# A change to a kernel

A Trainium2 kernel in Tile for eight cores. Each change is traced through the code before it is run; then its result is given, and at the end why.

## The reference

~~~python
import numpy as np
import jax
import jax.numpy as jnp
def _softmax(x, axis=-1):
    return jax.nn.softmax(x, axis=axis)
def _gelu(x):
    return jax.nn.gelu(x, approximate=True)
def _silu(x):
    return jax.nn.silu(x)
def _sigmoid(x):
    return jax.nn.sigmoid(x)
def _layernorm(x, axis=-1, eps=1e-05):
    m = jnp.mean(x, axis=axis, keepdims=True)
    v = jnp.var(x, axis=axis, keepdims=True)
    return (x - m) / jnp.sqrt(v + eps)
def _scatter_add(tgt, idx, src, axis=0):
    return tgt.at[idx].add(src)
def _segment_sum(src, seg, n):
    return jax.ops.segment_sum(src, seg, n)
kernel_name = 'mk_adaln_d1_jaxref_r8_846b46'
def setup_float32(seed: int=0):
    np.random.seed(seed)
    _w = jnp.asarray
    def _L0_attn_setup():
        import jax, jax.numpy as jnp
        import numpy as np
        N_FILTERS = 128
        N_HEADS = 16
        key = jax.random.key(0)
        k1, k2, k3 = jax.random.split(key, 3)
        x = jax.random.normal(k1, (8, 128, N_FILTERS), dtype=jnp.float32)
        w_qkv = jax.random.normal(k2, (N_FILTERS, N_FILTERS * 3), dtype=jnp.float32) * (0.02 / N_FILTERS) ** 0.5
        w_out = jax.random.normal(k3, (N_FILTERS, N_FILTERS), dtype=jnp.float32) * (0.02 / N_FILTERS) ** 0.5
        return {'x': x, 'w_qkv': w_qkv, 'w_out': w_out}
    _L0_attn_in = _L0_attn_setup()
    def _L0_ffn_setup():
        import jax, jax.numpy as jnp
        import numpy as np
        TOP_K = 2
        EPS = 1e-20
        def _moe(x, w_router, w_gate, w_up, w_down):
            B, S, D = x.shape
            E = w_router.shape[1]
            xf = x.reshape(-1, D)
            T = xf.shape[0]
            scores = jax.nn.softmax(xf @ w_router, axis=-1)
            topk_w, topk_idx = jax.lax.top_k(scores, TOP_K)
            topk_w = topk_w / (jnp.sum(topk_w, axis=-1, keepdims=True) + EPS)
            comb = jnp.zeros((T, E), dtype=xf.dtype).at[jnp.arange(T)[:, None], topk_idx].set(topk_w)
            g = jnp.einsum('td,edh->eth', xf, w_gate)
            u = jnp.einsum('td,edh->eth', xf, w_up)
            h = jax.nn.silu(g) * u
            out_e = jnp.einsum('eth,ehd->etd', h, w_down)
            y = jnp.einsum('etd,te->td', out_e, comb)
            return y.reshape(B, S, D)
        key = jax.random.key(0)
        ks = jax.random.split(key, 5)
        B, S, D, E, H = (2, 256, 128, 8, 176)
        sd = 1.0 / np.sqrt(D)
        sh = 1.0 / np.sqrt(H)
        return {'x': jax.random.normal(ks[0], (B, S, D), dtype=jnp.float32), 'w_router': jax.random.normal(ks[1], (D, E), dtype=jnp.float32) * sd, 'w_gate': jax.random.normal(ks[2], (E, D, H), dtype=jnp.float32) * sd, 'w_up': jax.random.normal(ks[3], (E, D, H), dtype=jnp.float32) * sd, 'w_down': jax.random.normal(ks[4], (E, H, D), dtype=jnp.float32) * sh}
    _L0_ffn_in = _L0_ffn_setup()
    _L0_c = _w((lambda *s: np.random.randn(*s).astype(np.float32) * 0.05)(8, 128))
    _L0_wmod = _w((lambda *s: np.random.randn(*s).astype(np.float32) * 0.05)(128, 6 * 128) * 128 ** (-0.5))
    _d = {'L0_attn_x': _L0_attn_in['x'], 'L0_attn_w_qkv': _L0_attn_in['w_qkv'], 'L0_attn_w_out': _L0_attn_in['w_out'], 'L0_ffn_w_router': _L0_ffn_in['w_router'], 'L0_ffn_w_gate': _L0_ffn_in['w_gate'], 'L0_ffn_w_up': _L0_ffn_in['w_up'], 'L0_ffn_w_down': _L0_ffn_in['w_down'], 'L0_c': _L0_c, 'L0_wmod': _L0_wmod}
    _x0 = _d['L0_attn_x']
    _d['L0_attn_x'] = jax.random.normal(jax.random.fold_in(jax.random.key(0), 1), (8, 512, 128), dtype=_x0.dtype)
    del _x0
    return _d
def reference_float32(L0_attn_x, L0_attn_w_qkv, L0_attn_w_out, L0_ffn_w_router, L0_ffn_w_gate, L0_ffn_w_up, L0_ffn_w_down, L0_c, L0_wmod):
    def _L0_attn_ref(x, w_qkv, w_out):
        import jax, jax.numpy as jnp
        import numpy as np
        N_FILTERS = 128
        N_HEADS = 16
        b, n, c = x.shape
        h = N_HEADS
        d = c // h
        qkv = jnp.einsum('bnc,ce->bne', x, w_qkv)
        q, k, v = jnp.split(qkv, 3, axis=-1)
        to_heads = lambda t: t.reshape(b, n, h, d).transpose(0, 2, 1, 3)
        q, k, v = (to_heads(q), to_heads(k), to_heads(v))
        scale = jnp.sqrt(jnp.asarray(c, jnp.float32))
        attn = jnp.einsum('bhnd,bhmd->bhnm', q, k) / scale
        attn = jax.nn.softmax(attn, axis=-1)
        out = jnp.einsum('bhnm,bhmd->bhnd', attn, v)
        out = out.transpose(0, 2, 1, 3).reshape(b, n, c)
        return jnp.einsum('bnc,co->bno', out, w_out)
    def _L0_ffn_ref(x, w_router, w_gate, w_up, w_down):
        import jax, jax.numpy as jnp
        import numpy as np
        TOP_K = 2
        EPS = 1e-20
        def _moe(x, w_router, w_gate, w_up, w_down):
            B, S, D = x.shape
            E = w_router.shape[1]
            xf = x.reshape(-1, D)
            T = xf.shape[0]
            scores = jax.nn.softmax(xf @ w_router, axis=-1)
            topk_w, topk_idx = jax.lax.top_k(scores, TOP_K)
            topk_w = topk_w / (jnp.sum(topk_w, axis=-1, keepdims=True) + EPS)
            comb = jnp.zeros((T, E), dtype=xf.dtype).at[jnp.arange(T)[:, None], topk_idx].set(topk_w)
            g = jnp.einsum('td,edh->eth', xf, w_gate)
            u = jnp.einsum('td,edh->eth', xf, w_up)
            h = jax.nn.silu(g) * u
            out_e = jnp.einsum('eth,ehd->etd', h, w_down)
            y = jnp.einsum('etd,te->td', out_e, comb)
            return y.reshape(B, S, D)
        return _moe(x, w_router, w_gate, w_up, w_down)
    x = L0_attn_x
    mod = (_silu(L0_c) @ L0_wmod).reshape(L0_c.shape[0], 6, 1, -1)
    sa, ca, ga, sb, cb, gb = (mod[:, 0], mod[:, 1], mod[:, 2], mod[:, 3], mod[:, 4], mod[:, 5])
    ga = (2 * (ga >= 0) - 1) * jnp.maximum(jnp.abs(ga), 0.25)
    gb = (2 * (gb >= 0) - 1) * jnp.maximum(jnp.abs(gb), 0.25)
    h = _layernorm(x, axis=-1) * (1 + ca) + sa
    x = x + ga * _L0_attn_ref(h, L0_attn_w_qkv, L0_attn_w_out)
    h = _layernorm(x, axis=-1) * (1 + cb) + sb
    x = x + gb * _L0_ffn_ref(h, L0_ffn_w_router, L0_ffn_w_gate, L0_ffn_w_up, L0_ffn_w_down)
    return x
_drawn_inputs = setup_float32
def setup_float32(seed=0):
    import zlib
    import numpy as np
    out = dict(_drawn_inputs(seed))
    spreads = {}
    factors = {'L0_attn_w_qkv': 22.25, 'L0_attn_w_out': 22.821}
    for name, (base, spread) in spreads.items():
        noise = np.random.default_rng([zlib.crc32(name.encode()), seed]).standard_normal(out[name].shape)
        drawn = base * np.exp(spread * noise) if base else spread * noise
        out[name] = jnp.asarray(drawn.astype(out[name].dtype))
    for name, factor in factors.items():
        out[name] = (out[name] * factor).astype(out[name].dtype)
    return out
def setup_inputs():
    return {k: jnp.asarray(v).astype(jnp.bfloat16) for k, v in setup_float32(0).items()}
def reference(**inputs):
    out = reference_float32(**{k: v.astype(jnp.float32) for k, v in inputs.items()})
    return jax.tree.map(lambda v: v.astype(jnp.bfloat16), out)
~~~

## The kernel

This version passes the check below. Parts that the changes do not touch are left out, as marked.

~~~python
from contextlib import ExitStack
import concourse.bass as bass
from concourse import mybir
from concourse.kernels.custom_comms.operand import get_peer_info
from concourse.libnrt import PhysicalAddress, logical_to_physical_core_id
F32 = mybir.dt.float32
BF16 = mybir.dt.bfloat16
ACT = mybir.ActivationFunctionType
OP = mybir.AluOpType
PSUM = bass.MemoryType.PSUM
N = 512
D = 128
H = 16
E = 8
HID = 176
NJ = E * HID // 128
EPS = 1e-5
SCALE = 128.0 ** -0.5
LIMIT = (60.0 / SCALE) ** 2
def input_shard_spec():
    mesh = ("core_a", "core_b", "hbm")
    return {"L0_attn_x": (mesh, None, None), "L0_c": (mesh, None)}
def pieces():
    out = []
    for j in range(NJ):
        lo, hi = j * 128, (j + 1) * 128
        for e in range(lo // HID, (hi - 1) // HID + 1):
            a, b = max(lo, e * HID), min(hi, (e + 1) * HID)
            out.append((j, e, a - lo, b - lo, a - e * HID, b - e * HID))
    return out
CHUNKS = ((0, 0, 128), (1, 0, 128), (2, 0, 128), (3, 0, 128))
SHIPS = ((0, 3), (3, 4))
PATIENCE = 0.1
SPRIO = 4
SPREAD = 2
HOP = {("PE", "PE"): 0.02, ("PE", "DVE"): 0.197, ("PE", "ACT"): 0.2, ("DVE", "PE"): 0.17, ("DVE", "DVE"): 0.127,
       ("DVE", "ACT"): 0.2, ("DVE", "POOL"): 0.14, ("ACT", "PE"): 0.175, ("ACT", "DVE"): 0.152, ("ACT", "ACT"): 0.2,
       ("ACT", "POOL"): 0.15, ("POOL", "DVE"): 0.12, ("POOL", "PE"): 0.2, ("POOL", "ACT"): 0.15, ("POOL", "POOL"): 0.1}
class Op:
    def __init__(self, eng, dur, deps, emit, prio, takes=False, shared=False):
        self.eng, self.dur, self.deps, self.emit, self.prio, self.takes = eng, dur, deps, emit, prio, takes
        self.shared = shared
        self.start = self.end = None
        self.freed_by = None
def order_ops(ops, slots):
    free = dict.fromkeys(("PE", "ACT", "DVE", "POOL"), 0.0)
    touched = {}
    left, taken, done = list(ops), [], []
    def ready(op):
        deps = op.deps
        if op.takes and len(taken) >= slots:
            deps = deps + [taken[-slots].freed_by]
        if op.shared:
            deps = deps + [o for e, o in touched.items() if e != op.eng]
        if any(d.end is None for d in deps):
            return None
        return max([0.0] + [d.end + HOP[d.eng, op.eng] for d in deps])
    while left:
        best = {}
        for op in left:
            r = ready(op)
            if r is None:
                continue
            best.setdefault(op.eng, []).append((max(r, free[op.eng]), op))
        picks = []
        for eng, cands in best.items():
            t0 = min(t for t, _ in cands)
            t, op = min(((t, op) for t, op in cands if t <= t0 + (PATIENCE if op.prio < 1 else 0.03)),
                        key=lambda c: (c[1].prio, c[0]))
            small = [(u, o) for u, o in cands if u + o.dur <= t + 0.03]
            picks.append(min(small, key=lambda c: (c[1].prio, c[0])) if small else (t, op))
        t, op = min(picks, key=lambda c: c[0])
        op.start, op.end = t, t + op.dur
        free[op.eng] = op.end
        if op.takes:
            taken.append(op)
        if op.shared:
            touched[op.eng] = op
        left.remove(op)
        done.append(op)
    return done
def kernel(tc, ins, outs):
    nc = tc.nc
    x_d, c_d = ins["L0_attn_x"], ins["L0_c"]
    out = outs[0]
    with ExitStack() as st:
        cp = st.enter_context(tc.tile_pool(name="const", bufs=1))
        wk = st.enter_context(tc.tile_pool(name="work", bufs=4))
        pp = st.enter_context(tc.tile_pool(name="probs", bufs=3))
        ps_s = st.enter_context(tc.tile_pool(name="ps_s", bufs=2, space=PSUM))
        ps_av = st.enter_context(tc.tile_pool(name="ps_av", bufs=1, space=PSUM))
        ps_m = st.enter_context(tc.tile_pool(name="ps_m", bufs=3, space=PSUM))
        xs = cp.tile([128, 4, D], BF16, name="xs")
        nc.sync.dma_start(out=xs[:], in_=x_d[0].rearrange("(p j) d -> p j d", p=128))
        cT = cp.tile([128, 1], BF16, name="cT")
        nc.scalar.dma_start(out=cT[:], in_=c_d[:, :].rearrange("o k -> k o"))
        x2 = cp.tile([64, D], BF16, name="x2")
        wmod = cp.tile([128, 6 * D], BF16, name="wmod")
        nc.scalar.dma_start(out=wmod[:], in_=ins["L0_wmod"][:, :])
        wqkv = cp.tile([128, 3 * D], BF16, name="wqkv")
        nc.sync.dma_start(out=wqkv[:], in_=ins["L0_attn_w_qkv"][:, :])
        wo = cp.tile([128, D], BF16, name="wo")
        nc.sync.dma_start(out=wo[:], in_=ins["L0_attn_w_out"][:, :])
        wr = cp.tile([128, E], BF16, name="wr")
        nc.sync.dma_start(out=wr[:], in_=ins["L0_ffn_w_router"][:, :])
        wg = cp.tile([128, E, HID], BF16, name="wg")
        nc.sync.dma_start(out=wg[:], in_=ins["L0_ffn_w_gate"].rearrange("e d h -> d e h"))
        wu = cp.tile([128, E, HID], BF16, name="wu")
        nc.sync.dma_start(out=wu[:], in_=ins["L0_ffn_w_up"].rearrange("e d h -> d e h"))
        ET = mybir.EngineType
        st.enter_context(tc.manual_schedule(engines={ET.PE, ET.Activation, ET.DVE, ET.Pool}))
        nc.sync.dma_start(out=x2[:], in_=x_d[0].rearrange("(p j) d -> p j d", p=128)[64:128, 3, :])
        junk = cp.tile([128, 512], BF16, name="junk")
        nc.vector.memset(junk[:], 0.0)
        ident = cp.tile([128, 128], BF16, name="ident")
# ... lines 116 to 118 left out
        nhalf = cp.tile([128, 4], F32, name="nhalf")
        nc.gpsimd.memset(nhalf[:], -0.5)
        mask = cp.tile([128, 8], F32, name="mask")
# ... lines 122 to 126 left out
        ind = cp.tile([128, 8], F32, name="ind")
# ... lines 128 to 130 left out
        blk = cp.tile([64, 32], BF16, name="blk")
        nc.gpsimd.memset(blk[:], 0.0)
        nc.gpsimd.tensor_copy(out=blk[:, 0:8], in_=mask[0:64, :])
        P = pieces()
        qT = cp.tile([128, 2, N], BF16, name="qT")
        nc.vector.memset(qT[64:128], 0.0)
        kT = cp.tile([128, 2, N], BF16, name="kT")
        nc.vector.memset(kT[64:128], 0.0)
        wd = cp.tile([128, len(P), D], BF16, name="wd")
# ... lines 140 to 142 left out
        vt = cp.tile([128, 4, H, 9], BF16, name="vt")
        tc_ = cp.tile([128, 1], F32, name="tc_")
        nc.scalar.activation(out=tc_[:], in_=cT[:], func=ACT.Tanh, scale=0.5)
        ch = cp.tile([128, 1], F32, name="ch")
        nc.gpsimd.tensor_scalar(out=ch[:], in0=cT[:], scalar1=0.5, scalar2=None, op0=OP.mult)
        s1 = cp.tile([128, 128], BF16, name="s1")
        nc.scalar.activation(out=s1[:], in_=tc_[:].to_broadcast([128, 128]), func=ACT.Identity, scale=ch[:], bias=ch[:])
        warm = ps_s.tile([128, 512], F32, tag="s", name="warm")
        for i in range(7):
            nc.tensor.matmul(warm[:], lhsT=junk[:, 0:128], rhs=junk[:], start=True, stop=True)
        pmod = ps_m.tile([128, 512], F32, tag="m", name="pmod")
# ... lines 154 to 160 left out
        st1 = cp.tile([128, 4, 6], F32, name="st1")
        mv1 = cp.tile([128, 4, 2], F32, name="mv1")
        ve1 = cp.tile([128, 4], F32, name="ve1")
        rs1 = cp.tile([128, 4], F32, name="rs1")
# ... lines 165 to 172 left out
        xn = cp.tile([128, 4, D], BF16, name="xn1")
        ptr = [ps_m.tile([128, 256], BF16, tag="m", name="ptr") for _ in range(2)]
        modT = cp.tile([128, 6], F32, name="modT")
        m1 = cp.tile([128, 6], F32, name="m1")
# ... lines 177 to 185 left out
        pm = cp.tile([128, 256], F32, name="pm")
        nc.scalar.copy(out=pm[:], in_=pmod[:, 128:384])
        hT = cp.tile([128, N], BF16, name="hT")
# ... lines 189 to 192 left out
        km = cp.tile([128, H, N], BF16, name="km")
        def mask_k(h):
            nc.vector.tensor_scalar(out=km[:, h, :], in0=kT[:, h // 8, :], scalar1=mask[:, h % 8:h % 8 + 1],
                                    scalar2=ind[:, h % 8:h % 8 + 1], op0=OP.mult, op1=OP.add)
        def project_qk(base, hf, name):
            t = ps_m.tile([128, 512], F32, tag="m", name=name)
            nc.tensor.matmul(t[0:64, :], lhsT=wqkv[:, base + hf * 64:base + (hf + 1) * 64], rhs=hT[:], start=True, stop=True)
            return t
# ... lines 201 to 206 left out
        pv = ps_m.tile([128, 512], F32, tag="m", name="pv")
# ... lines 208 to 215 left out
        C = 128
        HG = 2
        NG = H // HG
        NC = N // C
        wgf = wg[:].rearrange("p e h -> p (e h)")
        wuf = wu[:].rearrange("p e h -> p (e h)")
        gab = cp.tile([128, 256], F32, name="gab")
        sgn = cp.tile([128, 256], F32, name="sgn")
        wog = cp.tile([128, D], BF16, name="wog")
        gbh = cp.tile([128, 128], F32, name="gbh")
        wdg = cp.tile([128, len(P), D], BF16, name="wdg")
        sg, avs = {}, {}
        bank = ps_av.tile([128, 512], F32, name="bank")
        groups = [(ci, g) for ci, (_, _, n) in enumerate(CHUNKS) for g in range(H * n // 256)]
        def scores(G, s=None):
            ci, g = groups[G]
            tj, p0, n = CHUNKS[ci]
            hg = 256 // n
            if s is None:
                s = ps_s.tile([128, hg, 4, n], F32, tag="s", name="s")
            for i in range(hg):
                h = g * hg + i
                for kb in range(4):
                    nc.tensor.matmul(s[:, i, kb, :], lhsT=km[:, h, kb * 128:(kb + 1) * 128],
                                     rhs=qT[:, h // 8, tj * 128 + p0:tj * 128 + p0 + n], start=True, stop=True)
            sg[G] = s
        def probs(G, p=None):
            n = CHUNKS[groups[G][0]][2]
            p = p or pp.tile([128, 256 // n, 4, n], BF16, tag="p", name="p")
            nc.scalar.activation(out=p[:], in_=sg[G][:], func=ACT.Exp, scale=SCALE)
            sg[G] = p
        def values(G):
            ci, g = groups[G]
            n = CHUNKS[ci][2]
            hg = 256 // n
            if g == 0:
                avs[ci] = bank[0:n, 0:H * 9].rearrange("p (h e) -> p h e", h=H)
            for i in range(hg):
                h = g * hg + i
                for kb in range(4):
                    nc.tensor.matmul(avs[ci][:, h, :], lhsT=sg[G][:, i, kb, :], rhs=vt[:, kb, h, :],
                                     start=(kb == 0), stop=(kb == 3))
        sq = cp.tile([64, 2, 2, N], BF16, name="sq")
        safe = cp.tile([1, 1], mybir.dt.int32, name="safe")
        def square(i, hf):
            src = (qT, kT)[i]
            nc.gpsimd.tensor_tensor(out=sq[:, i, hf, :], in0=src[0:64, hf, :], in1=src[0:64, hf, :], op=OP.mult)
        def gates():
            nc.gpsimd.tensor_scalar(out=sgn[:], in0=pm[:], scalar1=0.0, scalar2=2.0, op0=OP.is_ge, op1=OP.mult)
            nc.gpsimd.tensor_scalar(out=sgn[:], in0=sgn[:], scalar1=-1.0, scalar2=None, op0=OP.add)
            nc.gpsimd.tensor_tensor(out=gab[:], in0=pm[:], in1=sgn[:], op=OP.mult)
            nc.gpsimd.tensor_scalar(out=gab[:], in0=gab[:], scalar1=0.25, scalar2=None, op0=OP.max)
            nc.gpsimd.tensor_tensor(out=gab[:], in0=gab[:], in1=sgn[:], op=OP.mult)
            nc.gpsimd.tensor_tensor(out=wog[:], in0=wo[:], in1=gab[:, 0:128], op=OP.mult)
            nc.gpsimd.tensor_scalar(out=gbh[:], in0=gab[:, 128:256], scalar1=0.5, scalar2=None, op0=OP.mult)
        def opening():
# ... lines 272 to 290 left out
            pn = ps_m.tile([128, N], F32, tag="m", name="pn")
# ... lines 292 to 295 left out
            nrm = cp.tile([128, 1], BF16, name="nrm")
# ... lines 297 to 300 left out
            pw = ps_m.tile([1, 128], F32, tag="m", name="pw")
            nc.tensor.matmul(pw[:], lhsT=nrm[:], rhs=ident[:], start=True, stop=True)
            row = cp.tile([1, 128], F32, name="row")
            nc.vector.tensor_copy(out=row[:], in_=pw[:])
            both = cp.tile([1, 64], F32, name="both")
            nc.vector.tensor_tensor(out=both[:], in0=row[:, 0:64], in1=row[:, 64:128], op=OP.mult)
            peak = cp.tile([1, 1], F32, name="peak")
# ... lines 308 to 310 left out
        neg = cp.tile([128, 2, 4, 128], BF16, name="neg")
        def with_row_max(flag, s1_):
            with tc.If(flag < 1):
# ... lines 314 to 325 left out
                for hf in range(2):
                    pt = ps_m.tile([128, N], BF16, tag="m", name="pt")
# ... lines 328 to 330 left out
                redo = cp.tile([128, HG, 4, C], BF16, name="redo")
# ... lines 332 to 358 left out
        for G in range(NG):
            probs(G)
            if G == NG - 2:
                flag = nc.values_load(safe[0:1, 0:1], min_val=0, max_val=1)
            next(q, None)
            if G < NG - 1:
                scores(G + 2)
            if G < NG - 2:
                values(G)
        spare = ps_s.tile([128, HG, 4, C], F32, tag="s", name="spare")
# ... lines 369 to 372 left out
        hot = ps_m.tile([128, 512], F32, tag="m", name="hot")
        for i in range(3):
            nc.tensor.matmul(hot[:], lhsT=junk[:, 0:128], rhs=junk[:], start=True, stop=True)
        na = sum(n == 128 for _, _, n in CHUNKS)
        recv = cp.tile([128, 8, na, D], BF16, name="recv")
        ysb = cp.tile([128, na, D], BF16, name="ysb")
        recv2 = cp.tile([64, 8, 2, D], BF16, name="recv2")
        ysb2 = cp.tile([64, 2, D], BF16, name="ysb2")
        ops, bank_free = [], []
        def op(eng, dur, deps, emit, prio, takes=False, shared=False):
            o = Op(eng, dur, deps, emit, prio, takes, shared)
            ops.append(o)
            return o
        def finish(ci, av_done):
            tj, p0, C = CHUNKS[ci]
            T = {}
            w = C / 128
            def new(pool, shape, dt, name, **kw):
                T[name] = pool.tile(shape, dt, tag=name + str(C), name=name, **kw)
                return T[name]
            chain, late = ci * 0.01, 20 + ci
            prio = chain
            res = (xs[:, tj, :] if C == 128 else xs[0:64, tj, :] if p0 == 0 else x2[:])
            po, pa = bank[:, 144:208].bitcast(BF16), bank[0:C, 208:336]
            pt, pr = bank[:, 336:400].bitcast(BF16), bank[0:C, 400:408]
            def e_rl():
                new(wk, [C, H, 1], F32, "rl")
                nc.vector.reciprocal(out=T["rl"][:], in_=avs[ci][:, :, 8:9])
            def e_o():
                new(wk, [C, H, 8], BF16, "o")
                nc.vector.tensor_tensor(out=T["o"][:], in0=avs[ci][:, :, 0:8], in1=T["rl"][:].to_broadcast([C, H, 8]),
                                        op=OP.mult)
            def e_to():
                nc.tensor.transpose(po[:, 0:C], T["o"][:].rearrange("p h e -> p (h e)"), ident[0:C, 0:C])
            last = ci == len(CHUNKS) - 1
            def e_oT():
                new(wk, [128, C], BF16, "oT")
                if last:
                    nc.scalar.copy(out=T["oT"][:], in_=po[:, 0:C])
                else:
                    nc.vector.tensor_copy(out=T["oT"][:], in_=po[:, 0:C])
            def e_pa():
                nc.tensor.matmul(pa, lhsT=ident[0:C, 0:C], rhs=res, start=True, stop=False)
                nc.tensor.matmul(pa, lhsT=T["oT"][:], rhs=wog[:], start=False, stop=True)
            def e_x1():
                new(wk, [C, D], F32, "x1")
                if last:
                    nc.scalar.copy(out=T["x1"][:], in_=pa)
                else:
                    nc.vector.tensor_copy(out=T["x1"][:], in_=pa)
            def e_bn():
                new(wk, [C, 6], F32, "st2")
                nc.vector.bn_stats(out=T["st2"][:], in_=pa)
            def e_ag():
                new(wk, [C, 2], F32, "mv2")
                nc.vector.bn_aggr(out=T["mv2"][:], in_=T["st2"][:])
            def e_ve():
                new(wk, [C, 1], F32, "ve2")
                nc.vector.tensor_scalar(out=T["ve2"][:], in0=T["mv2"][:, 1:2], scalar1=EPS, scalar2=None, op0=OP.add)
            def e_rs():
                new(wk, [C, 1], F32, "rs2")
                nc.gpsimd.tensor_tensor(out=T["rs2"][:], in0=T["ve2"][:], in1=nhalf[0:C, 0:1], op=OP.pow)
            def e_xn():
                new(wk, [C, D], BF16, "xn2")
                nc.vector.tensor_scalar(out=T["xn2"][:], in0=T["x1"][:], scalar1=T["mv2"][:, 0:1], scalar2=T["rs2"][:],
                                        op0=OP.subtract, op1=OP.mult)
            def e_pt():
                nc.tensor.transpose(pt[:, 0:C], T["xn2"][:], ident[0:C, 0:C])
            def e_h2():
                new(wk, [128, C], BF16, "h2")
                if last:
                    nc.scalar.activation(out=T["h2"][:], in_=pt[:, 0:C], func=ACT.Identity, scale=m1[:, 4:5],
                                         bias=modT[:, 3:4])
                    return
                nc.vector.tensor_scalar(out=T["h2"][:], in0=pt[:, 0:C], scalar1=m1[:, 4:5], scalar2=modT[:, 3:4],
                                        op0=OP.mult, op1=OP.add)
            def e_pr():
                nc.tensor.matmul(pr, lhsT=T["h2"][:], rhs=wr[:], start=True, stop=True)
            def e_lg():
                new(wk, [C, E], F32, "lg")
                nc.vector.tensor_copy(out=T["lg"][:], in_=pr)
            def e_top():
                new(wk, [C, 8], F32, "top")
                nc.vector.max(out=T["top"][:], in_=T["lg"][:])
            def e_nm():
                new(wk, [C, 1], F32, "nm")
                nc.vector.reduce_max(out=T["nm"][:], in_=T["lg"][:], axis=mybir.AxisListType.X, negate=True)
            def e_ex():
                new(wk, [C, E], F32, "ex")
                new(wk, [C, 1], F32, "z")
                nc.scalar.activation(out=T["ex"][:], in_=T["lg"][:], func=ACT.Exp, bias=T["nm"][:], accum_out=T["z"][:])
            def e_es():
                new(wk, [C, E], F32, "es")
                new(wk, [C, 1], F32, "s12")
                nc.vector.scalar_tensor_tensor(out=T["es"][:], in0=T["lg"][:], scalar=T["top"][:, 1:2], in1=T["ex"][:],
                                               op0=OP.is_ge, op1=OP.mult, accum_out=T["s12"][:])
            def e_sz():
                new(wk, [C, 1], F32, "sz")
                nc.vector.scalar_tensor_tensor(out=T["sz"][:], in0=T["z"][:], scalar=1e-20, in1=T["s12"][:],
                                               op0=OP.mult, op1=OP.add)
            def e_rc():
                nc.vector.reciprocal(out=T["sz"][:], in_=T["sz"][:])
            def e_cb():
                new(wk, [C, E], F32, "cb")
                nc.vector.tensor_scalar(out=T["cb"][:], in0=T["es"][:], scalar1=T["sz"][:], scalar2=None, op0=OP.mult)
            d = av_done
            free = list(bank_free)
            for eng, dur, fn in (("DVE", 0.165, e_rl), ("DVE", 0.2, e_o), ("PE", 0.07, e_to),
                                 ("ACT" if last else "DVE", 0.15, e_oT), ("PE", 0.14, e_pa)):
                d = op(eng, dur, [d] + (free if fn is e_pa else []), fn, prio, shared=True)
            pa_ = d
            waits = [pa_]
            x1 = op("ACT" if last else "DVE", 0.2, [pa_], e_x1, prio + 0.002, shared=True)
            for eng, dur, fn in (("DVE", 0.2, e_bn), ("DVE", 0.075, e_ag),
                                 ("DVE", 0.07, e_ve), ("POOL", 0.51, e_rs), ("DVE", 0.32, e_xn), ("PE", 0.07, e_pt),
                                 ("ACT" if last else "DVE", 0.3, e_h2)):
                d = op(eng, dur, [d, x1] if fn is e_xn else [d], fn, prio, shared=fn not in (e_ag, e_ve, e_rs, e_xn))
                waits.append(d)
                if fn is e_xn:
                    bank_free[:] = [x1, d]
            h2 = d
            def e_warm():
                if "gt" not in T:
                    T["gt"] = [ps_s.tile([128, 2, B, C], F32, tag="s", name="gt") for _ in range(2)]
                for i in range(4):
                    nc.tensor.matmul(T["gt"][1][:, 1, i, :], lhsT=junk[:, 0:128], rhs=junk[:, 0:C], start=True, stop=True)
            if last:
                for d in waits[:6]:
                    op("PE", 0.264, [d, exped[len(groups) - 1]], e_warm, 50)
            pr_ = op("PE", 0.03, [h2], e_pr, prio, shared=True)
            lg = op("DVE", 0.07, [pr_], e_lg, prio, shared=True)
            nm = op("DVE", 0.075, [lg], e_nm, 0.9)
            top = op("DVE", 0.075, [lg], e_top, 0.91)
            d = op("ACT", 0.245, [nm], e_ex, 0.9)
            cbd = op("DVE", 0.14, [d, top], e_es, 0.9)
            sz = op("DVE", 0.07, [cbd], e_sz, 0.95)
            rinv = op("DVE", 0.075, [sz], e_rc, 0.95)
            cb = op("DVE", 0.133, [rinv], e_cb, 0.95)
            dst = ysb[:, ci, :] if C == 128 else ysb2[:, int(p0 > 0), :]
            cols = 256 // C
            spans = [(j0, min(2 * cols if last else cols, NJ - j0)) for j0 in range(0, NJ, 2 * cols if last else cols)]
            B = 2 * cols if last else cols
            def e_gu(j0, n, which):
                def f():
                    if last:
                        if "gt" not in T:
                            T["gt"] = [ps_s.tile([128, 2, B, C], F32, tag="s", name="gt") for _ in range(2)]
                        i = j0 // B
                        if which == 0:
                            T["g", j0] = T["gt"][i // 2][:, i % 2]
                        else:
                            T["u", j0] = ps_m.tile([128, B, C], F32, tag="m", name="u")[:]
                    elif which == 0:
                        gu = ps_m.tile([128, 2, B, C], F32, tag="m", name="gu")
                        T["g", j0], T["u", j0] = gu[:, 0], gu[:, 1]
                    for i in range(n):
                        j = j0 + i
                        nc.tensor.matmul(T["gu"[which], j0][:, i, :], lhsT=(wgf, wuf)[which][:, j * 128:(j + 1) * 128],
                                         rhs=T["h2"][:], start=True, stop=True)
                return f
            def e_th(j0, n):
                def f():
                    tg = T["tg", j0] = wk.tile([128, B, C], F32, tag="tg%d" % last, name="tg", bufs=4)
                    nc.scalar.activation(out=tg[:, 0:n], in_=T["g", j0][:, 0:n], func=ACT.Tanh, scale=0.5)
                return f
            def e_hg(j0, n):
                def f():
                    hg = T["hg", j0] = wk.tile([128, B, C], BF16, tag="hg%d" % last, name="hg", bufs=4)
                    nc.vector.scalar_tensor_tensor(out=hg[:, 0:n], in0=T["tg", j0][:, 0:n], scalar=1.0,
                                                   in1=T["g", j0][:, 0:n], op0=OP.add, op1=OP.mult)
                return f
            def e_us(j0, n):
                def f():
                    us = wk.tile([128, B, C], BF16, tag="us%d" % last, name="us", bufs=3)
                    nc.scalar.copy(out=us[:, 0:n], in_=T["u", j0][:, 0:n])
                    T["u", j0] = us[:]
                return f
            def e_hh(j0, n):
                def f():
                    if j0 == 0:
                        new(wk, [128, NJ, C], BF16, "hh")
                    eng = nc.gpsimd if spread else nc.vector
                    eng.tensor_tensor(out=T["hh"][:, j0:j0 + n], in0=T["hg", j0][:, 0:n], in1=T["u", j0][:, 0:n],
                                      op=OP.mult)
                return f
            hhs = {}
            spread = ci == SPREAD
            gw = 0.066 * w
            for j0, n in spans:
                if last:
                    g = op("PE", n * gw, [h2, exped[len(groups) - 1]], e_gu(j0, n, 0), 3 + j0 * 0.01)
                    u = op("PE", n * gw, [h2], e_gu(j0, n, 1), 3.01 + j0 * 0.01, takes=True)
                else:
                    g = u = op("PE", 2 * n * gw, [h2], lambda j0=j0, n=n: (e_gu(j0, n, 0)(), e_gu(j0, n, 1)()), late,
                                takes=True)
                th = op("ACT", 0.05 + n * C / 1200, [g], e_th(j0, n), 1 + j0 * 0.01)
                us = u
                if last or spread:
                    us = op("ACT", 0.05 + n * C / 1200, [u, th], e_us(j0, n), 1.01 + j0 * 0.01)
                hg = op("DVE", 0.07 + n * C / 960, [us if spread else th], e_hg(j0, n), late + j0 * 0.01)
                if spread:
                    hh = op("POOL", 0.1 + n * C / 490, [hg, us], e_hh(j0, n), late - 0.25 + j0 * 0.01)
                else:
                    hh = op("DVE", 0.07 + n * C / (1900 if last else 960), [hg, us], e_hh(j0, n), late - 0.25 + j0 * 0.01)
                if last:
                    u.freed_by = us
                else:
                    g.freed_by = hg if spread else hh
                for j in range(j0, j0 + n):
                    hhs[j] = hh
            def e_py(half):
                def f():
                    if last and half == 0:
                        py = T["gt"][1][:, 1].rearrange("p a c -> p (a c)")
                    else:
                        py = ps_m.tile([128, 512], F32, tag="m", name="py")[:]
                    T["py", half] = py
                    for e in range(4 * half, 4 * half + 4):
                        mine = [i for i, q in enumerate(P) if q[1] == e]
                        for i in mine:
                            nc.tensor.matmul(py[0:C, (e % 4) * D:(e % 4 + 1) * D], lhsT=T["hh"][:, P[i][0], :],
                                             rhs=wdg[:, i, :], start=(i == mine[0]), stop=(i == mine[-1]))
                return f
            def e_prod(half):
                def f():
                    if half == 0:
                        T["prod"] = wk.tile([C, E, D], F32, tag="prod%d" % C, name="prod", bufs=2)
                    nc.vector.tensor_tensor(
                        out=T["prod"][:, 4 * half:4 * half + 4, :],
                        in0=T["py", half][0:C].rearrange("p (e d) -> p e d", e=4),
                        in1=T["cb"][:, 4 * half:4 * half + 4].unsqueeze(2).to_broadcast([C, 4, D]), op=OP.mult)
                return f
            def e_fold(k):
                def f():
                    t = T["prod"]
                    nc.gpsimd.tensor_tensor(out=t[:, 0:k, :], in0=t[:, 0:k, :], in1=t[:, k:2 * k, :], op=OP.add)
                return f
            def e_sum():
                nc.gpsimd.tensor_tensor(out=dst, in0=T["prod"][:, 0, :], in1=T["x1"][:], op=OP.add)
            def e_mix(half):
                def f():
                    if half == 0:
                        new(wk, [C, D], F32, "acc")
                        new(wk, [C, D], F32, "odd")
                    for e in range(4 * half, 4 * half + 4):
                        src = T["py", half][0:C, (e % 4) * D:(e % 4 + 1) * D]
                        acc = T["odd" if e % 2 else "acc"][:]
                        if e == 1:
                            nc.vector.tensor_scalar(out=acc, in0=src, scalar1=T["cb"][:, 1:2], scalar2=None, op0=OP.mult)
                            continue
                        nc.vector.scalar_tensor_tensor(out=acc, in0=src, scalar=T["cb"][:, e:e + 1],
                                                       in1=acc if e else T["x1"][:], op0=OP.mult, op1=OP.add)
                return f
            def e_y():
                nc.vector.tensor_tensor(out=dst, in0=T["acc"][:], in1=T["odd"][:], op=OP.add)
            parts, d = [], None
            for half in range(2):
                need = list({id(hhs[q[0]]): hhs[q[0]] for q in P if q[1] // 4 == half}.values())
                py = op("PE", 9 * 0.066, need, e_py(half), late - 0.3, takes=not (last and half == 0))
                if ci < SPREAD:
                    d = op("DVE", 0.61, [py, cb], e_prod(half), late - 0.4)
                else:
                    d = op("DVE", 1.05, [py, cb, x1] + parts, e_mix(half), late - 0.4)
                py.freed_by = d
                parts.append(d)
            if ci >= SPREAD:
                return op("DVE", 0.2, [d], e_y, late - 0.4)
            for k in (4, 2, 1):
                d = op("POOL", 0.1 + k * 0.3, [d] + parts, e_fold(k), late - 0.4)
            return op("POOL", 0.38, [d, x1], e_sum, late - 0.4)
        def e_wdg():
            nc.gpsimd.tensor_tensor(out=wdg[:], in0=wd[:], in1=gbh[:].unsqueeze(1).to_broadcast([128, len(P), D]), op=OP.mult)
        cc = []
        def open_collective():
            nc.gpsimd.memset(recv[:], 0.0)
            if na < 4:
                nc.gpsimd.memset(recv2[:], 0.0)
            cc.append(st.enter_context(tc.collective(replica_groups=[list(range(8))], shared_outs=[recv[:], recv2[:]],
                                                     sems=4)))
        def ship(k, dst, src, first):
            def f():
                sem = cc[0].sems[k]
                for arm in tc.SwitchCoreId([ET.Pool], n=128):
                    rank = arm.logical % 8
                    root = PhysicalAddress.from_phys(
                        logical_to_physical_core_id(arm.logical - rank, arm.node_id_4), node_id=arm.node_id_4)
                    if rank:
                        peer = get_peer_info(arm.pa, root)
                        cc[0].remote_dma(dst[:, rank], src, remote_sem=sem, pid=peer.peer_pid,
                                         routing_id=peer.peer_routing_id, dma_engine_mask=peer.peer_dma_mask)
                    else:
                        if first:
                            cc[0].wait_entry_barrier(synchronizes=[])
                        inc = 0
                        for r in range(1, 8):
                            peer = PhysicalAddress.from_phys(
                                logical_to_physical_core_id(arm.logical + r, arm.node_id_4), node_id=arm.node_id_4)
                            inc += bin(get_peer_info(peer, root).peer_dma_mask).count("1")
                        cc[0].wait_inc(sem, inc, acquire=[dst[:, 1:8]])
            return f
        def store(dst, mine, theirs):
            nc.sync.dma_start(out=dst[:, 0], in_=mine)
            nc.sync.dma_start(out=dst[:, 1:8], in_=theirs)
        full = out[:, :, :].rearrange("r (p j) d -> p r j d", p=128)
        av_done = {}
        scored, exped, valued = {}, {}, {}
        none = Op("ACT", 0, [], None, 0)
        none.end = 0.0
        for G in range(NG, len(groups)):
            ci, g = groups[G]
            n = CHUNKS[ci][2]
            if G >= NG + 2:
                scored[G] = op("PE", 0.53, [exped[G - 2]], lambda G=G: scores(G), SPRIO + G * 0.001)
            deps = [scored[G]] if G in scored else [none]
            if G - 3 in valued:
                deps.append(valued[G - 3])
            exped[G] = op("ACT", 0.904, deps, lambda G=G: probs(G), 10 + G * 0.001)
            valued[G] = op("PE", 0.18 if n == 128 else 0.42, [exped[G]], lambda G=G: values(G), 5 + G * 0.001, shared=True)
            if G + 1 == len(groups) or groups[G + 1][0] != ci:
                av_done[ci] = valued[G]
        av_done[0] = none
        ys = []
        for ci in range(len(CHUNKS)):
            first_op = len(ops)
            ys.append(finish(ci, av_done[ci]))
            read = ops[first_op + 1]
            for G in range(NG, len(groups)):
                if groups[G] == (ci + 1, 0):
                    valued[G].deps.append(read)
        pows = [o for o in ops if o.eng == "POOL" and o.prio < 1]
        wdg_op = op("POOL", 4.6, [pows[0]], e_wdg, 1.5)
        opened = op("POOL", 4.0, [pows[1], wdg_op], open_collective, 50)
        shipped = [opened]
        for o in pows[2:]:
            opened.deps = opened.deps
        for k, (ci, cj) in enumerate(SHIPS):
            if CHUNKS[ci][2] == 128:
                dst, src, mine = recv[:, :, ci:cj, :], ysb[:, ci:cj, :], ysb[:, ci:cj, :]
                o_dst = full[:, :, ci:cj, :]
            else:
                i = int(CHUNKS[ci][1] > 0)
                dst, src, mine = recv2[:, :, i, :], ysb2[:, i, :], ysb2[:, i, :]
                o_dst = full[64 * i:64 * i + 64, :, 3, :]
            def f(k=k, dst=dst, src=src, mine=mine, o_dst=o_dst):
                ship(k, dst, src, k == 0)()
                store(o_dst, mine, dst[:, 1:8])
            shipped.append(op("POOL", 1.2, [shipped[-1], ys[cj - 1]], f, 60))
        for o in ops:
            if o.emit is e_wdg:
                continue
        plan = order_ops(ops, 3)
        for o in plan:
            o.emit()
~~~

## The check

Each version is built for the chip and then run in the instruction-level simulator with its race detector on. The run must end, and the outputs must be finite and agree with the reference within bounds. A version can fail by a data race, a semaphore race, a deadlock, NaN or inf, wrong values, a read of memory that it has not written, or a refusal by the build. The simulator fills memory that was never written with NaN and refuses most reads of bytes that still belong to an earlier tile. Tile gives a tile its slot at its first write; tiles of one tag take their slots in the order in which the code first writes them, while other ready work may be reordered; a deadlock over slots is found when the kernel is built. The race detector takes semaphore waits and drains, with what follows from them, as order. Queue order serves between TensorE's matmuls and transposes, except in the row-tile case below; on another engine it does not order a compute instruction's write after an earlier compute instruction's read, whatever the distance. It also counts as data races, when nothing orders them, two engines on one PSUM bank and 32-partition quadrant, reads included; two matmuls from different row tiles of one tiling mode into one bank and quadrant; and two Pool instructions in which different Q7 cores both read or both write the same 16 partitions, the cores being counted from each operand's start partition. A wait on an engine's compute instruction covers its earlier compute instructions. Most reads of SBUF or PSUM bytes last written under another tensor's name are refused, padding included.

## Change 1, to the kernel above

~~~diff
--- before.py
+++ after.py
@@ -30,55 +30,29 @@
     return out
 CHUNKS = ((0, 0, 128), (1, 0, 128), (2, 0, 128), (3, 0, 128))
 SHIPS = ((0, 3), (3, 4))
-PATIENCE = 0.1
 SPRIO = 4
 SPREAD = 2
-HOP = {("PE", "PE"): 0.02, ("PE", "DVE"): 0.197, ("PE", "ACT"): 0.2, ("DVE", "PE"): 0.17, ("DVE", "DVE"): 0.127,
-       ("DVE", "ACT"): 0.2, ("DVE", "POOL"): 0.14, ("ACT", "PE"): 0.175, ("ACT", "DVE"): 0.152, ("ACT", "ACT"): 0.2,
-       ("ACT", "POOL"): 0.15, ("POOL", "DVE"): 0.12, ("POOL", "PE"): 0.2, ("POOL", "ACT"): 0.15, ("POOL", "POOL"): 0.1}
+ORDER = (
+    0, 2, 70, 71, 72, 4, 1, 7, 3, 73, 5, 8, 10, 6, 74, 76, 75, 77, 78, 13, 9, 79, 11, 14, 16, 12, 19, 17, 20, 80,
+    81, 15, 22, 82, 100, 25, 83, 18, 23, 101, 26, 21, 124, 28, 125, 24, 126, 96, 127, 102, 31, 112, 27, 29, 97, 32,
+    113, 103, 98, 99, 128, 34, 108, 130, 114, 131, 129, 84, 92, 37, 115, 132, 30, 35, 109, 93, 38, 286, 133, 110,
+    94, 134, 95, 85, 111, 40, 36, 104, 33, 39, 135, 136, 43, 137, 138, 166, 105, 41, 44, 167, 46, 106, 154, 42,
+    107, 45, 49, 168, 86, 178, 179, 158, 169, 47, 87, 155, 50, 159, 180, 48, 52, 88, 181, 156, 89, 90, 182, 116,
+    184, 91, 55, 183, 157, 146, 185, 140, 160, 117, 186, 161, 53, 56, 147, 58, 51, 54, 61, 287, 187, 59, 62, 118,
+    148, 139, 188, 149, 119, 60, 189, 190, 162, 150, 67, 163, 151, 141, 68, 164, 152, 165, 57, 191, 192, 64, 210,
+    205, 142, 153, 193, 143, 144, 69, 211, 206, 212, 195, 207, 235, 194, 236, 237, 238, 200, 201, 213, 196, 215,
+    216, 202, 239, 208, 197, 145, 170, 241, 198, 242, 243, 203, 172, 217, 240, 120, 121, 122, 123, 214, 244, 209,
+    204, 218, 245, 171, 65, 246, 247, 220, 225, 221, 254, 173, 275, 255, 276, 269, 263, 199, 256, 257, 226, 222,
+    227, 277, 271, 258, 265, 278, 223, 228, 279, 273, 270, 63, 230, 252, 264, 272, 266, 219, 174, 175, 229, 176,
+    224, 177, 259, 267, 260, 280, 231, 274, 268, 261, 253, 251, 232, 250, 281, 249, 283, 248, 66, 233, 262, 234,
+    282, 284, 285, 288, 289,
+)
 class Op:
     def __init__(self, eng, dur, deps, emit, prio, takes=False, shared=False):
         self.eng, self.dur, self.deps, self.emit, self.prio, self.takes = eng, dur, deps, emit, prio, takes
         self.shared = shared
         self.start = self.end = None
         self.freed_by = None
-def order_ops(ops, slots):
-    free = dict.fromkeys(("PE", "ACT", "DVE", "POOL"), 0.0)
-    touched = {}
-    left, taken, done = list(ops), [], []
-    def ready(op):
-        deps = op.deps
-        if op.takes and len(taken) >= slots:
-            deps = deps + [taken[-slots].freed_by]
-        if op.shared:
-            deps = deps + [o for e, o in touched.items() if e != op.eng]
-        if any(d.end is None for d in deps):
-            return None
-        return max([0.0] + [d.end + HOP[d.eng, op.eng] for d in deps])
-    while left:
-        best = {}
-        for op in left:
-            r = ready(op)
-            if r is None:
-                continue
-            best.setdefault(op.eng, []).append((max(r, free[op.eng]), op))
-        picks = []
-        for eng, cands in best.items():
-            t0 = min(t for t, _ in cands)
-            t, op = min(((t, op) for t, op in cands if t <= t0 + (PATIENCE if op.prio < 1 else 0.03)),
-                        key=lambda c: (c[1].prio, c[0]))
-            small = [(u, o) for u, o in cands if u + o.dur <= t + 0.03]
-            picks.append(min(small, key=lambda c: (c[1].prio, c[0])) if small else (t, op))
-        t, op = min(picks, key=lambda c: c[0])
-        op.start, op.end = t, t + op.dur
-        free[op.eng] = op.end
-        if op.takes:
-            taken.append(op)
-        if op.shared:
-            touched[op.eng] = op
-        left.remove(op)
-        done.append(op)
-    return done
 def kernel(tc, ins, outs):
     nc = tc.nc
     x_d, c_d = ins["L0_attn_x"], ins["L0_c"]
@@ -532,24 +506,24 @@
                 return f
             def e_th(j0, n):
                 def f():
-                    tg = T["tg", j0] = wk.tile([128, B, C], F32, tag="tg%d" % last, name="tg", bufs=4)
+                    tg = T["tg", j0] = wk.tile([128, B, C], F32, tag="tg%d" % last, name="tg", bufs=6)
                     nc.scalar.activation(out=tg[:, 0:n], in_=T["g", j0][:, 0:n], func=ACT.Tanh, scale=0.5)
                 return f
             def e_hg(j0, n):
                 def f():
-                    hg = T["hg", j0] = wk.tile([128, B, C], BF16, tag="hg%d" % last, name="hg", bufs=4)
+                    hg = T["hg", j0] = wk.tile([128, B, C], BF16, tag="hg%d" % last, name="hg", bufs=6)
                     nc.vector.scalar_tensor_tensor(out=hg[:, 0:n], in0=T["tg", j0][:, 0:n], scalar=1.0,
                                                    in1=T["g", j0][:, 0:n], op0=OP.add, op1=OP.mult)
                 return f
             def e_us(j0, n):
                 def f():
-                    us = wk.tile([128, B, C], BF16, tag="us%d" % last, name="us", bufs=3)
+                    us = wk.tile([128, B, C], BF16, tag="us%d" % last, name="us", bufs=6)
                     nc.scalar.copy(out=us[:, 0:n], in_=T["u", j0][:, 0:n])
                     T["u", j0] = us[:]
                 return f
             def e_hh(j0, n):
                 def f():
-                    if j0 == 0:
+                    if "hh" not in T:
                         new(wk, [128, NJ, C], BF16, "hh")
                     eng = nc.gpsimd if spread else nc.vector
                     eng.tensor_tensor(out=T["hh"][:, j0:j0 + n], in0=T["hg", j0][:, 0:n], in1=T["u", j0][:, 0:n],
@@ -595,7 +569,7 @@
                 return f
             def e_prod(half):
                 def f():
-                    if half == 0:
+                    if "prod" not in T:
                         T["prod"] = wk.tile([C, E, D], F32, tag="prod%d" % C, name="prod", bufs=2)
                     nc.vector.tensor_tensor(
                         out=T["prod"][:, 4 * half:4 * half + 4, :],
@@ -720,6 +694,5 @@
         for o in ops:
             if o.emit is e_wdg:
                 continue
-        plan = order_ops(ops, 3)
-        for o in plan:
-            o.emit()
+        for i in ORDER:
+            ops[i].emit()
~~~

### Trace

1. The diff, in order.
 - `PATIENCE`, `HOP` and `order_ops` go; the literal `ORDER`, indices into `ops`, replaces them. It fixes the emission order of every op and so touches all tags and PSUM banks.
 - `tg`, `hg`, `us` go to `bufs=6` (from 4, 4, 3).
 - `hh` and `prod` are created on first use (`not in T`) instead of at `j0 == 0` or `half == 0`.
 - The tail emits `ops[i].emit()`; `deps`, `takes` and `shared` are no longer consulted.

2. Numbering `ops`. `groups` has 4 x 8 = 32 entries.
 - The loop runs G = 8..31. G=8 gives exp 0, values 1; G=9 gives 2, 3. For G >= 10, scores is 4+3(G-10), exp is 5+3(G-10), values is 6+3(G-10). So G=29 is 61, 62, 63; G=30 is 64, 65, 66; G=31 is 67, 68, 69.
 - `finish(0)` starts at 70: rl 70, o 71, to 72, oT 73, pa 74, x1 75, bn..h2 76-82, pr..cb 83-91, six spans of four (gu, th, hg, hh) 92-115, py/prod 116-119, folds and sum 120-123.
 - `finish(1)` is 124-177. `finish(2)` (spread, five per span) is 178-234.
 - `finish(3)` starts at 235: rl 235, o 236, to 237, oT 238, pa 239, x1 240, bn..h2 241-247, six warm ops 248-253, pr..cb 254-262, three spans of six 263-280, py0 281, mix0 282, py1 283, mix1 284, y 285.
 - wdg 286, opened 287, ships 288 and 289: 290 ops, matching the largest entry of `ORDER`.

3. SBUF growth. Per partition: tg 2x1 KiB + 2x2 KiB, hg 2x0.5 + 2x1, us 3x0.5 + 3x1, so 13.5 KiB. The largest printed tile, `km`, is 16 KiB and `recv` is 8 KiB. The growth is small and is not a concern.

4. Lazy `hh`. Does the first span emitted differ from `j0 == 0`? For chunk 0 the gu order is 100 (j0=4), 96, 112, 108, 92, 104, and the first hh is 103 at j0=4. The guard `if "hh" not in T:` creates the tile there, so later spans write into the same tile. py0 (116) needs spans 0, 1, 2: hh 95, 99, 103 all come earlier. py1 (118) needs spans 2 to 5, and 107, 111, 115 also come earlier. Sound.

5. `m` slots, 3 buffers. Could a taker be emitted before its slot is released?
 - First: 100, 96, 112 take three; 108 comes after hh 103, 92 after hh 99, 104 after hh 115.
 - Middle: 116 follows 169 (releases 166); 146 follows 157; 118 follows 161.
 - Late: 215 follows 212 and 213; 170 follows 208; 225 follows 171; 276 follows 173; 270 follows 223; 264 follows 278; 283 follows 231.
 No cycle appears in these.

6. `p` slots, 3 buffers, and `s` slots, 2 buffers. The order near the end is 59, 62, 60, 67, 68, 57, 64, 69, ..., 65. Tile p31 (68) is written before p30 (65). If slots rotate, p31 takes p27's slot and waits for values(27)=57, emitted a little later. Between 68 and 57 stand 164, 152, 165, all DVE, so 57 on PE does not wait for 68: no cycle. For p30, p28's reader 60 is long past. `s`: s31 takes s28's slot (read by 59), s30 takes s29's (read by 62). The `gt` pair is first written at 275 and 269, after 68 and 65. No slot deadlock follows.

7. Chunk 0's attention hand-over. 70 and 71 read `avs[0]` before 1 (values 8) overwrites columns 0:144 of `bank`. Whether values(6) and values(7) precede lies in left-out lines. For chunk 1, values 1, 3, 6, 9, 12, 15, 18, 21 all come before 124. For chunk 2, values 24, 27, 30, 36, 33, 39, 42, 45 all come before 178. Both complete.

8. Chunk 3's hand-over. Are all eight values ops (G = 24..31: 48, 51, 54, 57, 60, 63, 66, 69) ahead of 235 and 236? The list reads `64, 210,` / `205, 142, 153, 193, 143, 144, 69, 211, 206, 212, 195, 207, 235, 194, 236`. 48, 51, 54, 60, 57 and 69 are earlier. But 63 stands in `273, 270, 63, 230`, 65 in `171, 65, 246`, and 66 in `248, 66, 233`. So values(29), exp(30) and values(30) follow rl(3) and o(3).
 - The recorded dependency was only `av_done[ci] = valued[G]` for G=31, so nothing in `ops` marks this.
 - G=29 is g=5, heads 10 and 11; G=30 is g=6, heads 12 and 13. `e_rl` reads `avs[ci][:, :, 8:9]` and `e_o` reads `avs[ci][:, :, 0:8]` for all 16 heads.

9. What do those bytes hold? `avs[ci] = bank[0:n, 0:H * 9]` is the same tile and columns for every chunk. Heads 10..13 still hold chunk 2's numerators and sums, from values 39 and 42. They are finite, written, and under the same tensor name, so no NaN and no refused read. Tile orders accesses by the emitted program, so it orders the late write after the read; no race. The result is that 4 of 16 heads for 128 tokens carry another token set's attention, which flows through `oT`, `pa`, x1, the layernorm, the router and the output. Nothing recomputes `o` after 66. This leads to wrong values.

10. The warm ops. `e_warm` writes `T["gt"][1][:, 1, i, :]` for i = 0..3 with `junk`, set by `memset(junk[:], 0.0)`: 512 columns of zeros, `start=True`. `e_py(0)` for the last chunk uses the same region, `py = T["gt"][1][:, 1]`. The list has `250, 281, 249, 283, 248, 66, 233, 262, 234,` / `282`. Ops 249 and 248 run on TensorE after py0 and before mix0. The Trainium skill's PSUM page says a `first_mm` matmul overwrites its output, and that PSUM writes land in issue order. Mix0 therefore reads zeros, and chunk 3 loses experts 0 to 3 entirely. A second certain fault, again finite.

11. Remaining edges. `bank` regions: pa(1)=128 follows 75 and 80; pt(2)=189 follows 136; pr(1)=137 follows lg 84; pr(2)=191 follows 138. wdg 286 precedes 116. Ship 288 follows 123, 177 and 234; 289 follows 285. 287 precedes both. These hold.

12. Weighing. No build refusal, slot cycle or unwritten read shows up in the printed lines. Steps 8-9 and 10 are both certain on every schedule and both give finite errors in tokens of chunk 3; a quarter of the heads and half of the experts are far beyond rounding. The forecast is that the run ends and the comparison with the reference fails.

Verdict before the run: it gives wrong values (chance of passing: 3 in 100).

### Result

The version gave wrong values.

~~~text
AssertionError: relative error 2.295470e-01 > 2e-2
assert 0.22954698335018633 < 0.02
~~~

## Trying a fix

Steps 8 to 10 found both faults behind relative error 2.295470e-01 against 2e-2: in `ORDER`, 63 and 66 follow 235 and 236, and 249 and 248 overwrite py0 (281) before 282. Emission must put each producer ahead of its reader, and the warm zeros ahead of py0.

~~~diff
--- before.py
+++ after.py
@@ -40,10 +40,10 @@
     107, 45, 49, 168, 86, 178, 179, 158, 169, 47, 87, 155, 50, 159, 180, 48, 52, 88, 181, 156, 89, 90, 182, 116,
     184, 91, 55, 183, 157, 146, 185, 140, 160, 117, 186, 161, 53, 56, 147, 58, 51, 54, 61, 287, 187, 59, 62, 118,
-    148, 139, 188, 149, 119, 60, 189, 190, 162, 150, 67, 163, 151, 141, 68, 164, 152, 165, 57, 191, 192, 64, 210,
+    148, 139, 188, 149, 119, 60, 189, 190, 162, 150, 67, 163, 151, 141, 68, 164, 152, 165, 57, 191, 192, 64, 63, 65, 66, 210,
     205, 142, 153, 193, 143, 144, 69, 211, 206, 212, 195, 207, 235, 194, 236, 237, 238, 200, 201, 213, 196, 215,
     216, 202, 239, 208, 197, 145, 170, 241, 198, 242, 243, 203, 172, 217, 240, 120, 121, 122, 123, 214, 244, 209,
-    204, 218, 245, 171, 65, 246, 247, 220, 225, 221, 254, 173, 275, 255, 276, 269, 263, 199, 256, 257, 226, 222,
-    227, 277, 271, 258, 265, 278, 223, 228, 279, 273, 270, 63, 230, 252, 264, 272, 266, 219, 174, 175, 229, 176,
-    224, 177, 259, 267, 260, 280, 231, 274, 268, 261, 253, 251, 232, 250, 281, 249, 283, 248, 66, 233, 262, 234,
+    204, 218, 245, 171, 246, 247, 220, 225, 221, 254, 173, 275, 255, 276, 269, 263, 199, 256, 257, 226, 222,
+    227, 277, 271, 258, 265, 278, 223, 228, 279, 273, 270, 230, 252, 264, 272, 266, 219, 174, 175, 229, 176,
+    224, 177, 259, 267, 260, 280, 231, 274, 268, 261, 253, 251, 232, 250, 249, 248, 281, 283, 233, 262, 234,
     282, 284, 285, 288, 289,
 )
~~~

All eight values ops of chunk 3 now precede 235, and all six warm ops precede 281. `ORDER` still holds 290 entries. No tile grows. With 63 ahead of 65, the `p` slots are free in emission order; 65 reads what 64 wrote, and both `s` tiles are read before 275. The `m` takers keep their order. A recount of `bank`, `hh` and `prod` shows no further misplaced op; a slip in a left-out line is the main risk. Chance of passing: 92 in 100.

The patched version passed the check.

The run confirms that the two reorderings together bring the output within bounds; neither was run alone, and the patched version was not run on a chip. The patch cures both faults and keeps the frozen list. The cause's "must put" the "warm zeros ahead of py0" is too strong: after 282 would serve too, since nothing reads that region later. The unused `deps` still lack both edges, so a list regenerated from them could repeat the faults.

## Why change 1 failed

The rule comes from the code: results follow the emitted program, and `ORDER` ignores `deps`. Tile keeps the accesses safe in the order in which they are emitted; it cannot know that a later producer was meant for an earlier reader, or that a filler should have come before the real write.

The recorded deps lacked both edges: `av_done[ci]` held only the last group's values op, and nothing tied the warm ops to py0. In the kernel before the change only the timing and priority choices of `order_ops` kept these apart.

A chip would execute the same program order and also compute wrong values (not run).

The trace in hindsight. Steps 8 to 10 decided it, finding both faults from the list itself, and they hold on a recount. One detail of step 7 is false: op 1 writes only heads 0 and 1, columns 0:18 of `bank`, not 0:144; the order it found, 70 and 71 before 1, holds. The first result settles the doubts about slots, space and unwritten reads: the build and the run ended. Step 7 left chunk 0's values 6 and 7 to unprinted lines. The patched version has neither fault: it emits 63, 66 and 69 before 235 and all six warm ops before 281, and it passed.

To carry over. When a frozen emission list replaces a scheduler, check for each reader that every partial writer of the data it is meant to read comes earlier, not only the last one. Check also that no filler matmul into a shared PSUM region falls between the real write and its read.
